# Expert row transposition moved from the tensor engine and PSUM to 32x32 Vector transposes, with quartered row loads and a permuted w1

A Trainium2 kernel in raw Bass, reviewed for correctness before it was run.

## The reference

~~~python
import numpy as np
import jax
import jax.numpy as jnp
def _softmax(x, axis=-1):
    return jax.nn.softmax(x, axis=axis)
def _gelu(x):
    return jax.nn.gelu(x, approximate=True)
def _silu(x):
    return jax.nn.silu(x)
def _sigmoid(x):
    return jax.nn.sigmoid(x)
def _layernorm(x, axis=-1, eps=1e-05):
    m = jnp.mean(x, axis=axis, keepdims=True)
    v = jnp.var(x, axis=axis, keepdims=True)
    return (x - m) / jnp.sqrt(v + eps)
def _scatter_add(tgt, idx, src, axis=0):
    return tgt.at[idx].add(src)
def _segment_sum(src, seg, n):
    return jax.ops.segment_sum(src, seg, n)
kernel_name = 'mk_prb_d2_jaxref_r4_730af6'
def setup_inputs(seed: int=0):
    np.random.seed(seed)
    _w = jnp.asarray
    def _L0_attn_setup():
        import jax, jax.numpy as jnp
        import numpy as np
        CHUNK = 32
        key = jax.random.key(seed)
        ks = jax.random.split(key, 7)
        B, T, D = (4, 2048, 256)
        s = 1.0 / np.sqrt(D)
        return {'x': jax.random.normal(ks[0], (B, T, D), jnp.float32), 'W_q': jax.random.normal(ks[1], (D, D), jnp.float32) * s, 'W_k': jax.random.normal(ks[2], (D, D), jnp.float32) * s, 'W_v': jax.random.normal(ks[3], (D, D), jnp.float32) * s, 'W_g': jax.random.normal(ks[4], (D, D), jnp.float32) * s, 'W_o': jax.random.normal(ks[5], (D, D), jnp.float32) * s, 'log_decay': jax.random.normal(ks[6], (D,), jnp.float32) * 0.1}
    _L0_attn_in = _L0_attn_setup()
    def _L0_ffn_setup():
        import jax, jax.numpy as jnp
        import numpy as np
        B, S, D = (4, 1024, 256)
        E, H = (16, 128)
        key = jax.random.key(seed)
        k0, k1, k2, k3 = jax.random.split(key, 4)
        std = 1.0 / np.sqrt(D)
        input_tensor = jax.random.normal(k0, (B, S, D), dtype=jnp.float32)
        expert_sel = jax.random.normal(k1, (E, D), dtype=jnp.float32) * std
        keys = jax.random.normal(k2, (E, D, H), dtype=jnp.float32) * std
        values = jax.random.normal(k3, (E, H, D), dtype=jnp.float32) * (1.0 / np.sqrt(E * H))
        return {'input_tensor': input_tensor, 'expert_sel': expert_sel, 'keys': keys, 'values': values}
    _L0_ffn_in = _L0_ffn_setup()
    def _L1_attn_setup():
        import jax, jax.numpy as jnp
        import numpy as np
        B, S, D, M, TOPK = (4, 512, 256, 4, 2)
        def _linear_scan(x_scan, a):
            def combine(c1, c2):
                a1, x1 = c1
                a2, x2 = c2
                return (a1 * a2, a2 * x1 + x2)
            _, h = jax.lax.associative_scan(combine, (a, x_scan), axis=-2)
            return h
        key = jax.random.key(seed)
        ks = jax.random.split(key, 8)
        s = 1.0 / np.sqrt(D)
        return {'x': jax.random.normal(ks[0], (B, S, D), jnp.float32), 'Wg': jax.random.uniform(ks[1], (M, D, D), jnp.float32, -s, s), 'bg': jax.random.uniform(ks[2], (M, D), jnp.float32, -s, s), 'Wv': jax.random.uniform(ks[3], (M, D, D), jnp.float32, -s, s), 'bv': jax.random.uniform(ks[4], (M, D), jnp.float32, -s, s), 'Wd': jax.random.uniform(ks[5], (M, D, D), jnp.float32, -s, s), 'bd': jnp.ones((M, D), jnp.float32), 'gate_W': jax.random.uniform(ks[6], (D, M), jnp.float32, -s, s)}
    _L1_attn_in = _L1_attn_setup()
    def _L1_ffn_setup():
        import jax, jax.numpy as jnp
        import numpy as np
        D_MODEL = 256
        D_FF = 1024
        NUM_EXPERTS = 8
        key = jax.random.key(seed)
        ks = jax.random.split(key, 8)
        scale_in = 1.0 / np.sqrt(D_MODEL)
        scale_ff = 1.0 / np.sqrt(D_FF)
        x = jax.random.normal(ks[0], (4, 512, D_MODEL), dtype=jnp.float32)
        gate_w = jax.random.uniform(ks[1], (NUM_EXPERTS, D_MODEL), jnp.float32, -scale_in, scale_in)
        gate_b = jax.random.uniform(ks[2], (NUM_EXPERTS,), jnp.float32, -scale_in, scale_in)
        expert_bias = jnp.zeros((NUM_EXPERTS,), dtype=jnp.float32)
        w1 = jax.random.uniform(ks[3], (NUM_EXPERTS, D_MODEL, D_FF), jnp.float32, -scale_in, scale_in)
        b1 = jax.random.uniform(ks[4], (NUM_EXPERTS, D_FF), jnp.float32, -scale_in, scale_in)
        w2 = jax.random.uniform(ks[5], (NUM_EXPERTS, D_FF, D_MODEL), jnp.float32, -scale_ff, scale_ff)
        b2 = jax.random.uniform(ks[6], (NUM_EXPERTS, D_MODEL), jnp.float32, -scale_ff, scale_ff)
        return {'x': x, 'gate_w': gate_w, 'gate_b': gate_b, 'expert_bias': expert_bias, 'w1': w1, 'b1': b1, 'w2': w2, 'b2': b2}
    _L1_ffn_in = _L1_ffn_setup()
    _d = {'L0_attn_x': _L0_attn_in['x'], 'L0_attn_W_q': _L0_attn_in['W_q'], 'L0_attn_W_k': _L0_attn_in['W_k'], 'L0_attn_W_v': _L0_attn_in['W_v'], 'L0_attn_W_g': _L0_attn_in['W_g'], 'L0_attn_W_o': _L0_attn_in['W_o'], 'L0_attn_log_decay': _L0_attn_in['log_decay'], 'L0_ffn_expert_sel': _L0_ffn_in['expert_sel'], 'L0_ffn_keys': _L0_ffn_in['keys'], 'L0_ffn_values': _L0_ffn_in['values'], 'L1_attn_Wg': _L1_attn_in['Wg'], 'L1_attn_bg': _L1_attn_in['bg'], 'L1_attn_Wv': _L1_attn_in['Wv'], 'L1_attn_bv': _L1_attn_in['bv'], 'L1_attn_Wd': _L1_attn_in['Wd'], 'L1_attn_bd': _L1_attn_in['bd'], 'L1_attn_gate_W': _L1_attn_in['gate_W'], 'L1_ffn_gate_w': _L1_ffn_in['gate_w'], 'L1_ffn_gate_b': _L1_ffn_in['gate_b'], 'L1_ffn_expert_bias': _L1_ffn_in['expert_bias'], 'L1_ffn_w1': _L1_ffn_in['w1'], 'L1_ffn_b1': _L1_ffn_in['b1'], 'L1_ffn_w2': _L1_ffn_in['w2'], 'L1_ffn_b2': _L1_ffn_in['b2']}
    _x0 = _d['L0_attn_x']
    _d['L0_attn_x'] = jax.random.normal(jax.random.fold_in(jax.random.key(seed), 1), (1, 4096, 256), dtype=_x0.dtype)
    del _x0
    return _d
def reference(L0_attn_x, L0_attn_W_q, L0_attn_W_k, L0_attn_W_v, L0_attn_W_g, L0_attn_W_o, L0_attn_log_decay, L0_ffn_expert_sel, L0_ffn_keys, L0_ffn_values, L1_attn_Wg, L1_attn_bg, L1_attn_Wv, L1_attn_bv, L1_attn_Wd, L1_attn_bd, L1_attn_gate_W, L1_ffn_gate_w, L1_ffn_gate_b, L1_ffn_expert_bias, L1_ffn_w1, L1_ffn_b1, L1_ffn_w2, L1_ffn_b2):
    def _L0_attn_ref(x, W_q, W_k, W_v, W_g, W_o, log_decay):
        import jax, jax.numpy as jnp
        import numpy as np
        CHUNK = 32
        B, T, D = x.shape
        C = CHUNK
        nc = T // C
        Q = x @ W_q.T
        K = x @ W_k.T
        V = x @ W_v.T
        decay = jax.lax.stop_gradient(jax.nn.sigmoid(log_decay[0]))
        pos = jnp.arange(C, dtype=x.dtype)
        diff = pos[:, None] - pos[None, :]
        mask = jnp.where(diff >= 0, decay ** diff, jnp.zeros((), x.dtype))
        Qc = Q.reshape(B, nc, C, D)
        Kc = K.reshape(B, nc, C, D)
        Vc = V.reshape(B, nc, C, D)
        S = jnp.einsum('bncd,bnkd->bnck', Qc, Kc) * mask
        O = jnp.einsum('bnck,bnkd->bncd', S, Vc).reshape(B, T, D)
        gate = jax.nn.sigmoid(x @ W_g.T)
        out = gate * O @ W_o.T + x
        return out
    def _L0_ffn_ref(input_tensor, expert_sel, keys, values):
        import jax, jax.numpy as jnp
        import numpy as np
        B, S, D = (4, 1024, 256)
        E, H = (16, 128)
        sel = jax.nn.sigmoid(jnp.einsum('bsd,ed->bse', input_tensor, expert_sel))
        scores = jax.nn.relu(jnp.einsum('bsd,edh->bseh', input_tensor, keys))
        out = jnp.einsum('bseh,ehv,bse->bsv', scores, values, sel)
        return out
    def _L1_attn_ref(x, Wg, bg, Wv, bv, Wd, bd, gate_W):
        import jax, jax.numpy as jnp
        import numpy as np
        B, S, D, M, TOPK = (4, 512, 256, 4, 2)
        def _linear_scan(x_scan, a):
            def combine(c1, c2):
                a1, x1 = c1
                a2, x2 = c2
                return (a1 * a2, a2 * x1 + x2)
            _, h = jax.lax.associative_scan(combine, (a, x_scan), axis=-2)
            return h
        gate_logits = jnp.einsum('bsd,dm->bsm', x, gate_W)
        top_vals, top_idx = jax.lax.top_k(gate_logits, TOPK)
        weights = jax.nn.softmax(top_vals, axis=-1)
        g = jnp.einsum('bsd,mde->mbse', x, Wg) + bg[:, None, None, :]
        v = jnp.einsum('bsd,mde->mbse', x, Wv) + bv[:, None, None, :]
        d = jnp.einsum('bsd,mde->mbse', x, Wd) + bd[:, None, None, :]
        x_scan = jax.nn.sigmoid(g) * jnp.tanh(v)
        a = 0.001 + 0.998 * jax.nn.sigmoid(d)
        h = _linear_scan(x_scan, a)
        comb = jnp.sum(jax.nn.one_hot(top_idx, M, dtype=x.dtype) * weights[..., None], axis=-2)
        return jnp.einsum('bsm,mbsd->bsd', comb, h)
    def _L1_ffn_ref(x, gate_w, gate_b, expert_bias, w1, b1, w2, b2):
        import jax, jax.numpy as jnp
        import numpy as np
        D_MODEL = 256
        D_FF = 1024
        NUM_EXPERTS = 8
        gate_logits = jnp.einsum('bsd,ed->bse', x, gate_w) + gate_b + expert_bias
        top_idx = jnp.argmax(gate_logits, axis=-1)
        out = jnp.zeros_like(x)
        for e in range(NUM_EXPERTS):
            mask = (top_idx == e)[..., None].astype(x.dtype)
            h = jax.nn.relu(jnp.einsum('bsd,df->bsf', x, w1[e]) + b1[e])
            y = jnp.einsum('bsf,fd->bsd', h, w2[e]) + b2[e]
            out = out + mask * y
        return out
    x = L0_attn_x
    xn = _layernorm(x, axis=-1)
    x = x + _L0_attn_ref(xn, L0_attn_W_q, L0_attn_W_k, L0_attn_W_v, L0_attn_W_g, L0_attn_W_o, L0_attn_log_decay) + _L0_ffn_ref(xn, L0_ffn_expert_sel, L0_ffn_keys, L0_ffn_values)
    xn = _layernorm(x, axis=-1)
    x = x + _L1_attn_ref(xn, L1_attn_Wg, L1_attn_bg, L1_attn_Wv, L1_attn_bv, L1_attn_Wd, L1_attn_bd, L1_attn_gate_W) + _L1_ffn_ref(xn, L1_ffn_gate_w, L1_ffn_gate_b, L1_ffn_expert_bias, L1_ffn_w1, L1_ffn_b1, L1_ffn_w2, L1_ffn_b2)
    return x
_drawn_inputs = setup_inputs
def setup_inputs(seed=0):
    import zlib
    import numpy as np
    out = dict(_drawn_inputs(seed))
    spreads = {'L1_attn_bd': (1.0, 0.6), 'L1_ffn_expert_bias': (0.0, 0.668)}
    factors = {'L0_ffn_expert_sel': 4.044,
     'L1_attn_Wg': 21.438,
     'L1_attn_bg': 200.0,
     'L1_attn_bv': 8.0,
     'L1_attn_Wd': 21.481,
     'L1_attn_gate_W': 3.233,
     'L1_ffn_gate_w': 2.777,
     'L1_ffn_gate_b': 8.0,
     'L1_ffn_w1': 3.189,
     'L1_ffn_b1': 43.356,
     'L1_ffn_b2': 33.162}
    for name, (base, spread) in spreads.items():
        noise = np.random.default_rng([zlib.crc32(name.encode()), seed]).standard_normal(out[name].shape)
        drawn = base * np.exp(spread * noise) if base else spread * noise
        out[name] = jnp.asarray(drawn.astype(out[name].dtype))
    for name, factor in factors.items():
        out[name] = (out[name] * factor).astype(out[name].dtype)
    return out
~~~

## The kernel before

This version passed the check below.

Parts that the change does not touch are left out, as marked.

~~~python
import numpy as np
import concourse.bass as bass
from concourse import mybir
F32 = mybir.dt.float32
F32R = mybir.dt.float32r
I32 = mybir.dt.int32
U32 = mybir.dt.uint32
ALU = mybir.AluOpType
ACT = mybir.ActivationFunctionType
AX = mybir.AxisListType
P = 128
T, D = 4096, 256
DC = D // P
GT = 512
GROUPS = T // GT
JT = GT // P
TILES = T // P
E0, H0 = 16, 128
M = 4
MC = M * DC
E1, F1 = 8, 1024
FJ = F1 // P
SLOT = 256
ST = SLOT // P
N_BIG, N_SMALL = T // SLOT, E1 - 1
NSLOT = N_BIG + N_SMALL
N_BLOCK = T // P + E1 - 1
ROUND = 3
N_ROUND = (NSLOT + 1) // ROUND
CHUNK = 32
NL = M + E1
VS = D + E0
EPS = 1e-5
XN_RING = 4
N_LATE = 6
N_STAGE = 4
N_WARM = 8
B_FIRST = 4
KB = 1024
def build(nc, a, out):
    base = (nc.sbuf_base + 31) // 32 * 32
    class Region:
        def __init__(self, start):
# ... lines 44 to 48 left out
    def sem(name):
        return nc.alloc_semaphore(name)
# ... lines 51 to 103 left out
    PW = {}
# ... lines 105 to 140 left out
    xs_b = rb("xs_b", [P, 2, GT], F32)
    h_b = rb("h_b", [P, 2, GT], F32)
    hw_b = rb("hw_b", [P, 2, GT], F32)
    rc = Region(at_bc)
    t32 = rc("t32", [P, FJ, SLOT], F32)
    eT_h = rc("eT_h", [P, FJ, SLOT], F32R)
    eT_l = rc("eT_l", [P, FJ, SLOT], F32R)
    sT_small = rc("sT_small", [P, DC, P], F32)
    rc.at = max(rc.at, rb.at)
    at_raw = rc.at
    raw1 = rc("raw1", [P, DC, F1], F32)
    raw2 = rc("raw2", [P, FJ, D], F32)
    rows = rc("rows", [P, ST, D], F32)
    sT_h = rc("sT_h", [P, DC, SLOT], F32R)
    sT_l = rc("sT_l", [P, DC, SLOT], F32R)
    y_sb = rc("y_sb", [P, ST, D], F32)
    b1c = rc("b1c", [P, ROUND, FJ], F32)
    b2b = rc("b2b", [P, D], F32)
    w1_h = rc("w1_h", [P, DC, F1], F32R)
    w1_l = rc("w1_l", [P, DC, F1], F32R)
    at_w2 = rc.at
    w2_h = rc("w2_h", [P, FJ, D], F32R)
    w2_l = rc("w2_l", [P, FJ, D], F32R)
    mix2 = mix_buffers(rc, "2", TILES - 2 * JT, TILES)
    w1_small = rc("w1_small", [P, DC, F1], F32)
    rl = Region(at_raw)
    first_y = rl("first_y", [P, B_FIRST - 1, JT, D], F32)
    late_y = rl("late_y", [P, GROUPS - B_FIRST + 1, JT, D], F32)
    late_x = rl("late_x", [P, GROUPS - B_FIRST, JT, D], F32)
    assert rl.at <= rc.at
    HALF = GT // 2
    xn1_r = Region(at_w2)("xn1_r", [P, XN_RING, JT, D], F32)
    rr = Region(at_raw)
    el = rr("el", [P, TILES, E1], F32)
    onehot = rr("onehot", [P, TILES, E1], F32)
    rt1 = rr("rt1", [P, TILES, E1], F32)
    w8 = rr("w8", [P, E1], F32)
    tot = rr("tot", [P, E1, TILES], F32)
# ... lines 179 to 200 left out
    assert rr.at - at_raw <= 16 * KB and end_a <= at_x1T + 8 * KB
    assert rc.at <= at_x1T and max(rb.at, at_raw + 16 * KB) <= at_post
    ps = nc.alloc_psum_tensor("ps", [P, 8, 512], F32)
    side2 = ps[:, 6:8, :]
    side4 = ps[:, 6:8, :].rearrange("p b (j d) -> p (b j) d", j=2)
    def yb(k, j):
        return ps[:, 2 + 2 * (k % 2) + j // 2, (j % 2) * D:(j % 2 + 1) * D]
    x1_d = nc.dram_tensor("x1_d", (GROUPS, P, JT, D), F32, kind="Internal").ap()
    xn1_d = nc.dram_tensor("xn1_d", (GROUPS, P, JT, D), F32, kind="Internal").ap()
    xT1_d = nc.dram_tensor("xT1_d", (GROUPS, 2, P, DC, GT), F32, kind="Internal").ap()
    wl_d = nc.dram_tensor("wl_d", (N_LATE, P, 2, DC, D), F32, kind="Internal").ap()
    comb_d = nc.dram_tensor("comb_d", (TILES, M, P), F32, kind="Internal").ap()
    xs_d = nc.dram_tensor("xs_d", (N_BLOCK * P, D), F32, kind="Internal").ap()
    y_d = nc.dram_tensor("y_d", (N_BLOCK * P, D), F32, kind="Internal").ap()
    x_v = a["x"][0].rearrange("(g j p) d -> g p j d", p=P, j=JT)
    out_v = out[0].rearrange("(g j p) d -> g p j d", p=P, j=JT)
    xs_v = xs_d.rearrange("(b p) d -> b p d", p=P)
    y_v = y_d.rearrange("(b p) d -> b p d", p=P)
    def cpo(w):
        return w.rearrange("(c p) o -> p c o", p=P)
    chunks = {}
    order = []
    def add_chunk(name, src, hi, lo):
        chunks[name] = (len(order), src, hi, lo)
        order.append(name)
    keys_v = cpo(a["keys"])
    vals_v = a["values"].rearrange("e h v -> h e v")
    for n in ("keys0", "v", "vals0", "qk", "g", "keys1", "vals1", "keys2", "vals2", "o", "keys3", "vals3"):
        if n.startswith("keys"):
            s = slice(int(n[4]) * 4 * H0, int(n[4]) * 4 * H0 + 4 * H0)
            add_chunk(n, keys_v[:, :, s], keys_h[:, :, s], keys_l[:, :, s])
        elif n.startswith("vals"):
# ... lines 233 to 283 left out
    O_STEP = 11
    USES = ["v01", "v23", "q", "g", "s", "t1", "lg", "o", "lt", "op", "t0", "t0b"]
    POST = ("t1", "lg", "lt")
    HI_USES = ["t1", "t0", "t0b"]
# ... lines 288 to 317 left out
    def t_hi(act, n, dst, src):
        act.wait_ge(side_full, n + 1)
        act.activation(dst, src, ACT.Copy).then_inc(side_hi, 1)
    def logits_T(act, n):
        act.wait_ge(side_full, n + 1)
        act.activation(lgT[0:2 * NL, :], ps[0:2 * NL, 6, :], ACT.Copy).then_inc(side_free, 1)
    def ln_stats(dve, x, st, bn, tiles=range(JT)):
        for j in tiles:
            dve.bn_stats(st[:, j, :], x[:, j, :]).then_inc(bn, 1)
    def ln_aggr(dve, st, mv, bn, mvs, g):
        wait_alone(dve, bn, JT * (g + 1))
        for j in range(JT):
            dve.bn_aggr(mv[:, j, :], st[:, j, :]).then_inc(mvs, 1)
    def ln_norm(dve, dst, x, mv, rs, rss, done, g, tiles=range(JT)):
        dve.wait_ge(rss, g + 1)
        for j in tiles:
            dve.tensor_scalar(out=dst[:, j, :], in0=x[:, j, :], scalar1=mv[:, j, 0:1],
                              scalar2=rs[:, j:j + 1], op0=ALU.subtract, op1=ALU.mult).then_inc(done, 1)
    def lo_of(dve, nh, dst, hi, src):
        dve.wait_ge(side_hi, nh + 1)
        dve.tensor_tensor(dst, src, hi.bitcast(F32), ALU.subtract).then_inc(side_free, 1)
    def ln1_stats(dve, g, tiles):
        if 0 in tiles:
# ... lines 341 to 347 left out
    def gate_logits(dve, g):
        dve.wait_ge(side_full, post_use(g, "lt")[0] + 1)
        parts = ps[:, 6, 0:JT * 2 * NL].rearrange("p (j h n) -> p j n h", j=JT, h=2)
        dve.tensor_reduce(logits[:, bass.ds(g * JT, JT), :], parts, AX.X, ALU.add).then_inc(side_free, 1)
    def transposes(pe, src, c):
        for j in range(JT):
# ... lines 354 to 392 left out
    def mixture_top(dve, link, mx):
# ... lines 394 to 397 left out
        link(dve.tensor_reduce(top[:, 1, :], cmp4[:], AX.X, ALU.add))
        dve.tensor_tensor(top[:, 3, :], top[:, 0, :], top[:, 1, :], ALU.subtract).then_inc(r_top, 1)
    def mixture_finish(dve, link, mx, part):
        n, rank, cmp4, top = mx["t1"] - mx["t0"], mx["rank"], mx["cmp4"], mx["top"]
# ... lines 402 to 452 left out
    xs_ok, a_ok, scan_ok, hst_a, hst_v, hw_ok, acc_ok = (
        sem(n) for n in ("xs_ok", "a_ok", "scan_ok", "hst_a", "hst_v", "hw_ok", "acc_ok"))
    fin_full, fin_sum, fin_ok, out_st = (sem(n) for n in ("fin_full", "fin_sum", "fin_ok", "out_st"))
    first_ok, first_st = sem("first_ok"), sem("first_st")
    y_in = [sem(f"y_in{g}") for g in range(B_FIRST - 1, GROUPS)]
    first_y_in = [sem(f"first_y_in{g}") for g in range(B_FIRST - 1)]
    late_x_in = [sem(f"late_x_in{g}") for g in range(B_FIRST, GROUPS)]
    r_io, r_v, r_ct, r_cs = sem("r_io"), sem("r_v"), sem("r_ct"), sem("r_cs")
    r_hot, r_cum, r_pos, r_slot = (sem(n) for n in ("r_hot", "r_cum", "r_pos", "r_slot"))
    xn_in = [sem(f"xn_in{b}") for b in range(XN_RING)]
    scat = [sem(f"scat{b}") for b in range(XN_RING)]
    b1_in, b2_in, rows_in, w1s_in = (sem(n) for n in ("b1_in", "b2_in", "rows_in", "w1s_in"))
    r1_in, r2_in = [sem(f"r1_in{h}") for h in (0, 1)], [sem(f"r2_in{h}") for h in (0, 1)]
    w1_hi, w1_lo, w2_hi, w2_lo = (sem(n) for n in ("w1_hi", "w1_lo", "w2_hi", "w2_lo"))
    T_full, sT_hi, sT_ok = sem("T_full"), sem("sT_hi"), sem("sT_ok")
    l1_full, t_ok, e_hi, e_ok, l2_part, ys_ok, y_st = (
        sem(n) for n in ("l1_full", "t_ok", "e_hi", "e_ok", "l2_part", "ys_ok", "y_st"))
    HALF1, HALF2 = F1 // 2, FJ // 2
    def rows_step(g):
        return {1: 5, 2: 3}.get(g, 2) if isinstance(g, int) else 2
    def mixed_on_dve(g):
        return isinstance(g, int) and g >= 2
    def final(g):
        return isinstance(g, int) and g == GROUPS - 1
    def last_step(g, i):
        return isinstance(g, int) and (g, i) == (GROUPS - 1, MC - 1)
    def blocks(r, k):
        r, k = r + k // ROUND, k % ROUND
        return (4 * r + ST * k, ST) if k < ST else (T // P + r, 1)
    def bigs(r, k):
        return ST * (r + k // ROUND) + min(k % ROUND, ST)
    def small(k):
        return k % ROUND == ST
    def bigs_left(r, k):
        return N_BIG - 1 - bigs(r, k) if isinstance(r, int) else N_BIG
    def every_slot(slot, eng):
# ... lines 489 to 493 left out
        for k in range(NSLOT - ROUND * (N_ROUND - 1)):
            slot(N_ROUND - 1, k)
    def left(r, k):
        return NSLOT - 1 - ROUND * r - k if isinstance(r, int) else NSLOT
    def late_sum(g):
# ... lines 499 to 502 left out
    with nc.Block("all") as block:
        FIRST_SPLITS = {0: ["g"], 1: ["keys1"], 2: ["vals1"], 3: ["keys2"], 4: ["vals2"], 5: ["o"],
# ... lines 505 to 507 left out
        FIRST_LOADS = ["v", "qk", "vals0"]
# ... lines 509 to 514 left out
        LATE_SPLITS = {2: ["l0"], 4: ["l1"], 6: ["l2"], 8: ["l3"], 10: ["l4"], 12: ["l5"]}
        LAST_SPLITS = {2: ["b00"], 4: ["b01"], 6: ["b02"], 8: ["b10"], 10: ["b11"], 12: ["b12"]}
# ... lines 517 to 568 left out
        def _(pool):
            pool.memset(ident[:], 0.0).then_inc(consts, 1)
            pool.memset(ones[:], 1.0).then_inc(consts, 1)
            pool.memset(tri[:], 1.0).then_inc(consts, 1)
# ... lines 573 to 633 left out
        def _(act):
            act.dma_start(x_in[:, 2:4, :], x_v[0][:, 2:4, :]).then_inc(x_ld, 16)
            act.dma_start(decay[:, 1:2], on_all(a["log_decay"][0:1])).then_inc(dec_in, 16)
            def split(name):
# ... lines 638 to 644 left out
                if name == "keys0":
                    hi, raw = other_keys(hi), other_keys(raw)
                act.activation(hi, raw, ACT.Copy).then_inc(w_hi, 1)
            def relu_hi(g, k, first):
                act.wait_ge(h_full, E0 * g + k + 1)
# ... lines 650 to 654 left out
            def values(g, half, first):
                n = use(g, "v01" if half == 0 else "v23", first)
                act.wait_ge(side_full, n + 1)
                act.activation(sel[:, 2 * half:2 * half + 2, :], side2[:, :, D:VS], ACT.Sigmoid).then_inc(sel_ok, 1)
                act.activation(v32[:, 2 * half:2 * half + 2, :], side2[:, :, 0:D], ACT.Copy).then_inc(side_free, 1)
            def body(g, first, last):
                splits = FIRST_SPLITS if first else LAST_SPLITS if last else late_splits(g)
# ... lines 662 to 673 left out
                for k in range(E0):
# ... lines 675 to 689 left out
                    if k == 3 and first:
                        act.wait_ge(small_in, 16 * 4)
                        act.activation(gw[:, :, 0, :], gw_raw[:], ACT.Copy).then_inc(gw_ready, 1)
                    if k == 2:
                        act.wait_ge(side_full, use(g, "g", first) + 1)
# ... lines 695 to 700 left out
                    if k == 7:
                        act.wait_ge(o_gate, g + 1)
                        act.activation(oT_h[:], sig_g[:], ACT.Copy).then_inc(o_hi, 1)
                    if k == O_STEP:
                        act.wait_ge(side_full, use(g, "op", first) + 1)
                        if not first:
                            act.wait_ge(acc23, N23 * (g - 1) + O_STEP + 2)
                        act.activation(otmp[:], side4[:, 2:4, :], ACT.Copy).then_inc(o_23, 1)
                    if k == 10 and last:
                        mixture_sigmoids(act, mix1, 1)
# ... lines 711 to 717 left out
            act.wait_ge(k0_in, 16)
            act.activation(expert0(keys_h), expert0(staged("keys0")), ACT.Copy).then_inc(k0_hi, 1)
            split("keys0")
            for c in range(DC):
# ... lines 722 to 731 left out
        def _(dve):
            linked = [0]
            RANK_AT = [5, 6, 7, 9]
# ... lines 735 to 738 left out
            def split(name):
# ... lines 740 to 742 left out
                if name == "keys0":
                    hi, lo, raw = other_keys(hi), other_keys(lo), other_keys(raw)
                dve.tensor_tensor(lo, raw, hi.bitcast(F32), ALU.subtract).then_inc(w_lo, 1)
            def xT_lo(nh, c):
                lo_of(dve, nh + c, xT_l[:, c, :], xT_h[:, c, :], ps[:, 6 + c, :])
            def relu_lo(g, k):
                dve.wait_ge(h_hi, E0 * g + k + 1)
                dve.scalar_tensor_tensor(out=hT_l[:, k % 2, :], in0=ps[:, k % 2, :], scalar=0.0,
                                         in1=hT_h[:, k % 2, :].bitcast(F32), op0=ALU.max,
                                         op1=ALU.subtract).then_inc(h_lo, 1)
            def decay_mask():
                dve.wait_ge(dec_s, 1)
# ... lines 755 to 757 left out
            def body(g, first, last):
# ... lines 759 to 770 left out
                for k in range(E0):
# ... lines 772 to 812 left out
                    if k == 8:
                        dve.wait_ge(o_hi, g + 1)
                        dve.tensor_tensor(oT_l[:], sig_g[:], oT_h[:].bitcast(F32), ALU.subtract).then_inc(side_free, 1)
                    if k == 5 and not last:
                        dve.wait_ge(x_ld, 16 * (g + 2))
# ... lines 818 to 835 left out
                    if k == 5 and first:
                        dve.wait_ge(gw_ready, 1)
                        dve.tensor_tensor(gw[:, :, 1, :], gw_raw[:], gw[:, :, 0, :].bitcast(F32), ALU.subtract).then_inc(gw_ready, 1)
                        dve.tensor_tensor(ebias[:], ebias[:], gate_b[:], ALU.add).then_inc(e_bias, 1)
                    if k == 5 and last:
# ... lines 841 to 855 left out
            dve.tensor_tensor(expert0(keys_l), expert0(staged("keys0")), expert0(keys_h).bitcast(F32),
                              ALU.subtract).then_inc(k0_lo, 1)
            ln_norm(dve, xn, x_in, mv0, rstd0, rs_a, xn0, 0, range(0, 2))
            ln_norm(dve, xn, x_in, mv0, rstd0, rs0, xn0, 0, range(2, 4))
# ... lines 860 to 1013 left out
        def _(sp):
            def load_x1T(g):
# ... lines 1016 to 1019 left out
                for part in (0, 1):
                    sp.dma_start(x1T[:, bass.ds(ring(g), 1), part, :, :].bitcast(F32),
                                 xT1_d[bass.ds(g, 1), part].rearrange("a p c t -> p a c t")).then_inc(x1T_in, 16)
            def load_comb(g):
                if not zero(g):
# ... lines 1025 to 1030 left out
            def body(g, last=False):
# ... lines 1032 to 1034 left out
                if not zero(g):
                    wait_alone(sp, fin_ok, g)
                    if g >= B_FIRST:
                        sp.dma_start(out_v[g - 1], late_sum(g - 1)).then_inc(out_st, 16)
# ... lines 1039 to 1075 left out
            def raw1_half(nb, h, e):
# ... lines 1077 to 1079 left out
                sp.dma_start(raw1[:, :, f],
                             a["w1"][bass.ds(e, 1), h].rearrange("a p c f -> p (a c) f")).then_inc(r1_in[h], 16)
            def load_w1_small(r, e):
                if not zero(r):
                    wait_alone(sp, l1_full, FJ // 2 * ROUND * r)
                for h in (0, 1):
                    sp.dma_start(w1_small[:, :, h * HALF1:(h + 1) * HALF1],
                                 a["w1"][bass.ds(e, 1), h].rearrange("a p c f -> p (a c) f")).then_inc(w1s_in, 16)
            def raw2_half(n, h, e):
                if not zero(n):
                    wait_alone(sp, w2_lo, 2 * (n - 1) + h + 1)
                j = slice(h * HALF2, (h + 1) * HALF2)
                sp.dma_start(raw2[:, j, :],
                             a["w2"][bass.ds(e, 1), h].rearrange("a p j d -> p (a j) d")).then_inc(r2_in[h], 16)
            def load_rows(r, k):
                n = ROUND * r + k
                if not zero(n):
                    wait_alone(sp, T_full, n)
                b, st = blocks(r, k)
                sp.dma_start(rows[:, 0:st, :], xs_v[bass.ds(b, st)].rearrange("b p d -> p b d")).then_inc(rows_in, 16)
            def load_b1(n, k, e):
                if not (isinstance(n, int) and n < ROUND):
                    wait_alone(sp, t_ok, FJ * (n - ROUND + 1))
                if not zero(n):
                    wait_alone(sp, b1_in, 16 * n)
                sp.dma_start(b1c[:, k % ROUND, :], a["b1"][bass.ds(e, 1)].rearrange("a p j -> p (a j)")).then_inc(b1_in, 16)
            def store_y(r, k):
                wait_alone(sp, ys_ok, ROUND * r + k + 1)
                b, st = blocks(r, k)
                sp.dma_start(y_v[bass.ds(b, st)].rearrange("b p d -> p b d"), y_sb[:, 0:st, :]).then_inc(y_st, 16)
            def load_b2(e):
                sp.dma_start(b2b[:], a["b2"][bass.ds(e, 1)].to_broadcast((P, D))).then_inc(b2_in, 16)
            ahead = {}
            def expert_at(r, o):
# ... lines 1114 to 1163 left out
            for g in range(B_FIRST - 1):
                sp.wait_ge(first_ok, g + 1)
                sp.dma_start(out_v[g], first_res[g]).then_inc(first_st, 16)
            sp.wait_ge(fin_ok, GROUPS)
            sp.dma_start(out_v[GROUPS - 1][:, 0:2, :], late_sum(GROUPS - 1)[:, 0:2, :]).then_inc(out_st, 16)
            sp.wait_ge(first_st, 16 * (B_FIRST - 1))
            sp.wait_ge(out_st, 16 * (GROUPS - B_FIRST + 2))
        @block.tensor
        def _(pe):
# ... lines 1173 to 1189 left out
            def last_rows():
                g = GROUPS - 1
                pe.wait_ge(fin_ok, g)
                pe.wait_ge(acc_ok, 6 * g + 4)
                pe.wait_ge(hw_ok, MC * g + MC - 1)
# ... lines 1195 to 1201 left out
            def to_rows(g):
                if zero(g):
                    pe.wait_ge(r_pos, 1)
                else:
                    pe.wait_ge(fin_ok, g)
                for c in range(DC):
                    pe.wait_ge(acc_ok, 6 * (g + 1) - DC + 1 + c)
# ... lines 1209 to 1211 left out
            def body(g):
                pe.wait_ge(x1T_in, 32 * (g + 1))
                for i in range(1 if zero(g) else 0, MC):
# ... lines 1215 to 1225 left out
                    if zero(g) and i == 4:
                        post_logits(pe, GROUPS - 1)
                    if zero(g) and i == 5:
                        post_rows(pe, GROUPS - 1)
                    if isinstance(g, int) and (g, i) == (1, 0):
                        pe.wait_ge(side_free, post_use(GROUPS - 1, "lt")[2])
                        pe.wait_ge(r_hot, 2)
                        hot = onehot[:].rearrange("p t e -> p (t e)")
                        pe.matmul(ps[:, 7, 0:256], tri[:], hot, start=True, stop=True)
                        pe.matmul(ps[:, 7, 256:512], ones[:], hot, start=True, stop=True).then_inc(r_cum, 1)
                    if i == rows_step(g) and not zero(g):
                        to_rows(g - 1)
                    if i == MC - 3 and isinstance(g, int) and g == B_FIRST - 1:
                        pe.wait_ge(fin_ok, g)
                        rows_T(0, 0)
            def rows_T(r, k):
                n, (_, st) = ROUND * r + k, blocks(r, k)
                pe.wait_ge(rows_in, 16 * (n + 1))
                if not zero(n):
                    pe.wait_ge(sT_ok, n)
                for c in range(DC):
                    for i in range(st):
                        last_mm = pe.transpose(ps[:, 6, (c * st + i) * P:(c * st + i + 1) * P],
                                               rows[:, i, c * P:(c + 1) * P], ident[:])
                last_mm.then_inc(T_full, 1)
            def slot(r, k):
                n, (_, st) = ROUND * r + k, blocks(r, k)
                W = st * P
                pe.wait_ge(sT_ok, n + 1)
                for q in range(FJ // 2):
                    if not zero(n):
                        pe.wait_ge(t_ok, FJ * (n - 1) + 2 * q + 2)
                    elif q == 3:
                        pe.wait_ge(act_g, 3 * MC * B_FIRST)
                    if q in (0, 2):
                        if small(k):
                            pe.wait_ge(w1s_in, 32 * (r + 1))
                        else:
                            pe.wait_ge(w1_lo, 2 * bigs(r, k) + 1 + q // 2)
                    for j in (2 * q, 2 * q + 1):
                        f = slice(j * P, (j + 1) * P)
                        for c in range(DC):
                            if small(k):
                                last_mm = pe.matmul(ps[:, q, (j % 2) * W:(j % 2 + 1) * W], w1_small[:, c, f],
                                                    sT_small[:, c, :], start=c == 0, stop=c == DC - 1)
                                continue
                            last_mm = mm3(pe, ps[:, q, (j % 2) * W:(j % 2 + 1) * W], w1_h[:, c, f], w1_l[:, c, f],
                                          sT_h[:, c, 0:W], sT_l[:, c, 0:W], c == 0, c == DC - 1)
                    last_mm.then_inc(l1_full, 1)
                if left(r, k) > 0:
                    rows_T(r, k + 1)
                if not zero(n):
                    pe.wait_ge(ys_ok, n)
                for j in range(FJ):
                    if j % 2 == 0:
                        pe.wait_ge(e_ok, FJ // 2 * n + j // 2 + 1)
                    if j in (0, HALF2):
                        pe.wait_ge(w2_lo, 2 * n + 1 + j // HALF2)
                    for i in range(st):
                        t = slice(i * P, (i + 1) * P)
                        dst = ps[:, 4 + i, 0:D]
                        pe.matmul(dst, eT_h[:, j, t], w2_h[:, j, :], start=j == 0, stop=False)
                        pe.matmul(dst, eT_h[:, j, t], w2_l[:, j, :], start=False, stop=False)
# ... lines 1289 to 1302 left out
        def _(act):
            def step(g, i):
# ... lines 1305 to 1326 left out
                if i >= 2 and not final(g):
                    act.activation(hstate[:, i - 2:i - 1], h_b[:, i % 2, GT - 1:GT], ACT.Copy).then_inc(hst_a, 1)
                act.wait_ge(act_g, 3 * n + 3)
                act.activation(a_b[:, i % 2, :], act_o[:, i % 2, 2, :], ACT.Copy, scale=0.998,
                               bias=0.001).then_inc(a_ok, 1)
            def w1_half(nb, n, h):
                act.wait_ge(r1_in[h], 16 * (nb + 1))
                if not zero(nb):
                    act.wait_ge(l1_full, FJ // 2 * n + 2 * (h + 1))
                f = slice(h * HALF1, (h + 1) * HALF1)
                act.activation(w1_h[:, :, f], raw1[:, :, f], ACT.Copy).then_inc(w1_hi, 1)
            def w2_half(s, h):
                act.wait_ge(r2_in[h], 16 * (s + 1))
                if not zero(s):
                    act.wait_ge(l2_part, 2 * (s - 1) + h + 1)
                j = slice(h * HALF2, (h + 1) * HALF2)
                act.activation(w2_h[:, j, :], raw2[:, j, :], ACT.Copy).then_inc(w2_hi, 1)
            def rows_hi(r, k):
                n, (_, st) = ROUND * r + k, blocks(r, k)
                act.wait_ge(T_full, n + 1)
                turned = ps[:, 6, 0:DC * st * P].rearrange("p (c t) -> p c t", c=DC)
                if small(k):
                    act.activation(sT_small[:], turned, ACT.Copy).then_inc(sT_ok, 1)
                else:
                    act.activation(sT_h[:], turned, ACT.Copy).then_inc(sT_hi, 1)
            def relu(n, k, q, W):
                act.wait_ge(l1_full, FJ // 2 * n + q + 1)
                if q == 0:
                    act.wait_ge(b1_in, 16 * (n + 1))
                if not zero(n):
                    act.wait_ge(e_ok, FJ // 2 * (n - 1) + q + 1)
                elif q == 0:
                    act.wait_ge(xs_ok, MC * B_FIRST)
                for j in (2 * q, 2 * q + 1):
                    act.activation(t32[:, j, 0:W], ps[:, q, (j % 2) * W:(j % 2 + 1) * W], ACT.Relu,
                                   bias=b1c[:, k, j:j + 1]).then_inc(t_ok, 1)
            def round_e(n, q, W):
                act.wait_ge(t_ok, FJ * n + 2 * (q + 1))
                if zero(n) and q == 0:
                    act.wait_ge(scan_ok, MC * B_FIRST)
                j = slice(2 * q, 2 * q + 2)
                act.activation(eT_h[:, j, 0:W], t32[:, j, 0:W], ACT.Copy).then_inc(e_hi, 1)
            def slot(r, k):
                n, (_, st) = ROUND * r + k, blocks(r, k)
                if not zero(n):
                    w2_half(n, 1)
                for q in range(FJ // 2):
                    relu(n, k, q, st * P)
                    round_e(n, q, st * P)
                    if zero(n) and q == 1:
                        w2_half(n, 1)
                    if q == 1 and not small(k) and bigs_left(r, k) > 0:
                        w1_half(bigs(r, k) + 1, n, 0)
                if left(r, k) > 0:
                    rows_hi(r, k + 1)
                    if not small(k) and bigs_left(r, k) > 0:
                        w1_half(bigs(r, k) + 1, n, 1)
                    w2_half(n + 1, 0)
                if left(r, k) == 0:
                    mixture_sigmoids(act, mix2, 2)
                    act.wait_ge(r_ct, 1)
                    mixture_copy(act, mix2, 7).then_inc(r_cs, 1)
            g = GROUPS - 1
            for i in range(MC):
                step(0, i)
                if i == 2:
                    act.wait_ge(xT1_st, 1 + 32 * g)
# ... lines 1394 to 1409 left out
            for i in range(MC):
                step(GROUPS - 1, i)
            act.wait_ge(fin_ok, GROUPS + 1)
            act.dma_start(out_v[GROUPS - 1][:, 2:4, :], late_sum(GROUPS - 1)[:, 2:4, :]).then_inc(out_st, 16)
        @block.gpsimd
        def _(pool):
# ... lines 1416 to 1443 left out
            SCATTER_AT = [(1, 3), (1, 5), (1, 7), (2, 0), (2, 1), (2, 2), (2, 4), (2, 6)]
# ... lines 1445 to 1479 left out
        def _(dve):
# ... lines 1481 to 1583 left out
            LATE_ADDS = {(4, 3): [3], (4, 6): [4], (5, 4): [0], (5, 5): [5], (5, 7): [6], (6, 4): [1], (6, 5): [2],
# ... lines 1585 to 1627 left out
            def total(g):
                if g < B_FIRST:
                    dve.wait_ge(x1b_in, 16 * (g + 1))
                if g < B_FIRST - 1:
                    if zero(g):
                        dve.wait_ge(comb_st, 16)
                    dve.wait_ge(fin_full, g + 1)
                    dve.tensor_tensor(first_res[g], side4, x1_b[:], ALU.add).then_inc(fin_ok, 1)
                    return
                dve.wait_ge(fin_sum, g - B_FIRST + 2)
                y = late_sum(g)
                if g == GROUPS - 1:
                    for half in (0, 1):
                        j = slice(2 * half, 2 * half + 2)
                        dve.wait_ge(fin_full, g + 1 + half)
                        dve.tensor_tensor(y[:, j, :], side4[:, j, :], y[:, j, :], ALU.add).then_inc(fin_ok, 1)
                    return
                dve.wait_ge(fin_full, g + 1)
                dve.tensor_tensor(y, side4, y, ALU.add).then_inc(fin_ok, 1)
            def w1_half(nb, h):
                dve.wait_ge(w1_hi, 2 * nb + h + 1)
                f = slice(h * HALF1, (h + 1) * HALF1)
                dve.tensor_tensor(w1_l[:, :, f], raw1[:, :, f], w1_h[:, :, f].bitcast(F32), ALU.subtract).then_inc(w1_lo, 1)
            def rows_lo(r, k):
                dve.wait_ge(sT_hi, bigs(r, k) + 1)
                dve.tensor_tensor(sT_l[:], ps[:, 6, :].rearrange("p (c t) -> p c t", c=DC), sT_h[:].bitcast(F32),
                                  ALU.subtract).then_inc(sT_ok, 1)
            def w2_half(s, h):
                dve.wait_ge(w2_hi, 2 * s + h + 1)
                j = slice(h * HALF2, (h + 1) * HALF2)
                dve.tensor_tensor(w2_l[:, j, :], raw2[:, j, :], w2_h[:, j, :].bitcast(F32), ALU.subtract).then_inc(w2_lo, 1)
            def low_e(n, q, W):
                dve.wait_ge(e_hi, FJ // 2 * n + q + 1)
                j = slice(2 * q, 2 * q + 2)
                dve.tensor_tensor(eT_l[:, j, 0:W], t32[:, j, 0:W], eT_h[:, j, 0:W].bitcast(F32),
                                  ALU.subtract).then_inc(e_ok, 1)
            def rows_out(r, k):
                n, (_, st) = ROUND * r + k, blocks(r, k)
                dve.wait_ge(l2_part, 2 * (n + 1))
                dve.wait_ge(b2_in, 16 * (n + 1))
                if not zero(n):
                    dve.wait_ge(y_st, 16 * n)
                dve.tensor_tensor(y_sb[:, 0:st, :], ps[:, 4:4 + st, 0:D], b2b[:].unsqueeze(1).to_broadcast((P, st, D)),
                                  ALU.add).then_inc(ys_ok, 1)
            def mixture_pieces(slots_left):
                if slots_left == 1:
                    for j in range(M):
                        mixture_rank(dve, link, mix2, j)
                    mixture_top(dve, link, mix2)
                else:
                    mixture_finish(dve, link, mix2, 2)
            def slot(r, k):
                n, (_, st) = ROUND * r + k, blocks(r, k)
                if not zero(n):
                    rows_out(*((r, k - 1) if k else (r - 1, ROUND - 1)))
                if not zero(n):
                    w2_half(n, 1)
                for q in range(FJ // 2):
                    low_e(n, q, st * P)
                    if zero(n) and q == 1:
                        w2_half(n, 1)
                    if q == 1 and not small(k) and bigs_left(r, k) > 0:
                        w1_half(bigs(r, k) + 1, 0)
                if left(r, k) > 0:
                    if not small(k + 1):
                        rows_lo(r, k + 1)
                    if not small(k) and bigs_left(r, k) > 0:
                        w1_half(bigs(r, k) + 1, 1)
                    w2_half(n + 1, 0)
                if left(r, k) < 2:
                    mixture_pieces(left(r, k))
            g = GROUPS - 1
            for tiles in (range(0, 2), range(2, 4)):
# ... lines 1701 to 1714 left out
            for g in range(1, B_FIRST):
                for i in range(MC):
                    step(g, i)
                    if (g, i) == (1, 0):
                        count_blocks()
                    if (g, i) == (1, 1):
                        row_positions()
                    if (g, i) == (2, 1):
                        expert_table()
                    if i == rows_step(g) + 1:
                        total(g - 1)
                    if g == B_FIRST - 1 and i in (4, 6):
                        w1_half(0, (i - 4) // 2)
                    if g == B_FIRST - 1 and i == MC - 3:
                        rows_lo(0, 0)
            w2_half(0, 0)
            every_slot(slot, dve)
            rows_out(N_ROUND - 1, NSLOT - 1 - ROUND * (N_ROUND - 1))
            for g in range(B_FIRST, GROUPS):
                for i in range(MC):
                    step(g, i)
                    for f in LATE_ADDS.get((g, i), []):
                        add_y(f)
                    if i == rows_step(g) + 1:
                        total(g - 1)
            total(g)
def kernel(**inputs):
# ... lines 1742 to 1746 left out
    host = {
        "x": c(i["L0_attn_x"]),
        "wqk": c(np.stack([i["L0_attn_W_q"], i["L0_attn_W_k"]])),
        "wg": c(i["L0_attn_W_g"].T),
        "wv": c(np.concatenate([i["L0_attn_W_v"].T, i["L0_ffn_expert_sel"].T], axis=1)),
        "wo": c(i["L0_attn_W_o"].T),
        "log_decay": c(i["L0_attn_log_decay"]),
        "keys": c(np.transpose(i["L0_ffn_keys"], (1, 0, 2)).reshape(D, E0 * H0)),
        "values": c(i["L0_ffn_values"]),
        "wgvd": c(np.stack([i["L1_attn_Wg"], i["L1_attn_Wv"], i["L1_attn_Wd"]])),
        "scan_bias": c(np.stack([i["L1_attn_bg"], i["L1_attn_bv"], i["L1_attn_bd"]]).reshape(3, MC, P).transpose(2, 0, 1)),
        "gates": c(np.concatenate([i["L1_attn_gate_W"], i["L1_ffn_gate_w"].T], axis=1)),
        "gate_b": c(i["L1_ffn_gate_b"]),
        "expert_bias": c(i["L1_ffn_expert_bias"]),
        "w1": c(i["L1_ffn_w1"].reshape(E1, DC, P, 2, F1 // 2).transpose(0, 3, 2, 1, 4)),
        "b1": c(i["L1_ffn_b1"].reshape(E1, FJ, P).transpose(0, 2, 1)),
        "w2": c(i["L1_ffn_w2"].reshape(E1, 2, FJ // 2, P, D).transpose(0, 1, 3, 2, 4)),
        "b2": c(i["L1_ffn_b2"]),
    }
    nc = bacc.Bacc("TRN2", target_bir_lowering=False, num_devices=1)
    aps = {n: nc.dram_tensor(n, v.shape, mybir.dt.from_np(v.dtype), kind="ExternalInput").ap() for n, v in host.items()}
    out = nc.dram_tensor("out", (1, T, D), F32, kind="ExternalOutput").ap()
    build(nc, aps, out)
    r = run_bass_kernel_spmd(nc, [host], core_ids=[0])
    return r.results[0]["out"]
~~~

## The change

The routed rows of the expert FFN no longer pass through PE transposes and PSUM bank 6. Four DMAs place each 64-column quarter of the rows on its own 32 partitions, and one Vector 32x32 block transpose then gives the contraction layout directly in SBUF. The host permutes `w1` in the same way, so the contraction order still agrees. This frees PE time, a PSUM bank and one ScalarE copy per small slot.

~~~diff
--- before.py
+++ after.py
@@ -27,8 +27,9 @@
 N_BLOCK = T // P + E1 - 1
 ROUND = 3
 N_ROUND = (NSLOT + 1) // ROUND
 CHUNK = 32
+Q32 = 32
 NL = M + E1
 VS = D + E0
 EPS = 1e-5
 XN_RING = 4
@@ -149,9 +150,9 @@
     rc.at = max(rc.at, rb.at)
     at_raw = rc.at
     raw1 = rc("raw1", [P, DC, F1], F32)
     raw2 = rc("raw2", [P, FJ, D], F32)
-    rows = rc("rows", [P, ST, D], F32)
+    rows = rc("rows", [P, ST * P // Q32, DC * Q32], F32)
     sT_h = rc("sT_h", [P, DC, SLOT], F32R)
     sT_l = rc("sT_l", [P, DC, SLOT], F32R)
     y_sb = rc("y_sb", [P, ST, D], F32)
     b1c = rc("b1c", [P, ROUND, FJ], F32)
@@ -162,8 +163,9 @@
     w2_h = rc("w2_h", [P, FJ, D], F32R)
     w2_l = rc("w2_l", [P, FJ, D], F32R)
     mix2 = mix_buffers(rc, "2", TILES - 2 * JT, TILES)
     w1_small = rc("w1_small", [P, DC, F1], F32)
+    sT32 = rc("sT32", [P, DC, SLOT], F32)
     rl = Region(at_raw)
     first_y = rl("first_y", [P, B_FIRST - 1, JT, D], F32)
     late_y = rl("late_y", [P, GROUPS - B_FIRST + 1, JT, D], F32)
     late_x = rl("late_x", [P, GROUPS - B_FIRST, JT, D], F32)
@@ -213,9 +215,9 @@
     xs_d = nc.dram_tensor("xs_d", (N_BLOCK * P, D), F32, kind="Internal").ap()
     y_d = nc.dram_tensor("y_d", (N_BLOCK * P, D), F32, kind="Internal").ap()
     x_v = a["x"][0].rearrange("(g j p) d -> g p j d", p=P, j=JT)
     out_v = out[0].rearrange("(g j p) d -> g p j d", p=P, j=JT)
-    xs_v = xs_d.rearrange("(b p) d -> b p d", p=P)
+    xs_q = xs_d.rearrange("(g r) (b k) -> b r g k", r=Q32, b=P // Q32)
     y_v = y_d.rearrange("(b p) d -> b p d", p=P)
     def cpo(w):
         return w.rearrange("(c p) o -> p c o", p=P)
     chunks = {}
@@ -463,9 +465,9 @@
     scat = [sem(f"scat{b}") for b in range(XN_RING)]
     b1_in, b2_in, rows_in, w1s_in = (sem(n) for n in ("b1_in", "b2_in", "rows_in", "w1s_in"))
     r1_in, r2_in = [sem(f"r1_in{h}") for h in (0, 1)], [sem(f"r2_in{h}") for h in (0, 1)]
     w1_hi, w1_lo, w2_hi, w2_lo = (sem(n) for n in ("w1_hi", "w1_lo", "w2_hi", "w2_lo"))
-    T_full, sT_hi, sT_ok = sem("T_full"), sem("sT_hi"), sem("sT_ok")
+    turned, sT_hi, sT_ok = sem("turned"), sem("sT_hi"), sem("sT_ok")
     l1_full, t_ok, e_hi, e_ok, l2_part, ys_ok, y_st = (
         sem(n) for n in ("l1_full", "t_ok", "e_hi", "e_ok", "l2_part", "ys_ok", "y_st"))
     HALF1, HALF2 = F1 // 2, FJ // 2
     def rows_step(g):
@@ -1093,11 +1095,15 @@
                              a["w2"][bass.ds(e, 1), h].rearrange("a p j d -> p (a j) d")).then_inc(r2_in[h], 16)
             def load_rows(r, k):
                 n = ROUND * r + k
                 if not zero(n):
-                    wait_alone(sp, T_full, n)
+                    wait_alone(sp, turned, n)
                 b, st = blocks(r, k)
-                sp.dma_start(rows[:, 0:st, :], xs_v[bass.ds(b, st)].rearrange("b p d -> p b d")).then_inc(rows_in, 16)
+                n_q = P // Q32
+                for q in range(n_q):
+                    quarter = slice(q * Q32, (q + 1) * Q32)
+                    sp.dma_start(rows[quarter, 0:st * n_q, :],
+                                 xs_q[q][:, bass.ds(b * n_q, st * n_q), :]).then_inc(rows_in, 16)
             def load_b1(n, k, e):
                 if not (isinstance(n, int) and n < ROUND):
                     wait_alone(sp, t_ok, FJ * (n - ROUND + 1))
                 if not zero(n):
@@ -1234,25 +1240,15 @@
                         pe.matmul(ps[:, 7, 0:256], tri[:], hot, start=True, stop=True)
                         pe.matmul(ps[:, 7, 256:512], ones[:], hot, start=True, stop=True).then_inc(r_cum, 1)
                     if i == rows_step(g) and not zero(g):
                         to_rows(g - 1)
-                    if i == MC - 3 and isinstance(g, int) and g == B_FIRST - 1:
-                        pe.wait_ge(fin_ok, g)
-                        rows_T(0, 0)
-            def rows_T(r, k):
-                n, (_, st) = ROUND * r + k, blocks(r, k)
-                pe.wait_ge(rows_in, 16 * (n + 1))
-                if not zero(n):
-                    pe.wait_ge(sT_ok, n)
-                for c in range(DC):
-                    for i in range(st):
-                        last_mm = pe.transpose(ps[:, 6, (c * st + i) * P:(c * st + i + 1) * P],
-                                               rows[:, i, c * P:(c + 1) * P], ident[:])
-                last_mm.then_inc(T_full, 1)
             def slot(r, k):
                 n, (_, st) = ROUND * r + k, blocks(r, k)
                 W = st * P
-                pe.wait_ge(sT_ok, n + 1)
+                if small(k):
+                    pe.wait_ge(turned, n + 1)
+                else:
+                    pe.wait_ge(sT_ok, bigs(r, k) + 1)
                 for q in range(FJ // 2):
                     if not zero(n):
                         pe.wait_ge(t_ok, FJ * (n - 1) + 2 * q + 2)
                     elif q == 3:
@@ -1271,10 +1267,8 @@
                                 continue
                             last_mm = mm3(pe, ps[:, q, (j % 2) * W:(j % 2 + 1) * W], w1_h[:, c, f], w1_l[:, c, f],
                                           sT_h[:, c, 0:W], sT_l[:, c, 0:W], c == 0, c == DC - 1)
                     last_mm.then_inc(l1_full, 1)
-                if left(r, k) > 0:
-                    rows_T(r, k + 1)
                 if not zero(n):
                     pe.wait_ge(ys_ok, n)
                 for j in range(FJ):
                     if j % 2 == 0:
@@ -1341,15 +1335,10 @@
                     act.wait_ge(l2_part, 2 * (s - 1) + h + 1)
                 j = slice(h * HALF2, (h + 1) * HALF2)
                 act.activation(w2_h[:, j, :], raw2[:, j, :], ACT.Copy).then_inc(w2_hi, 1)
             def rows_hi(r, k):
-                n, (_, st) = ROUND * r + k, blocks(r, k)
-                act.wait_ge(T_full, n + 1)
-                turned = ps[:, 6, 0:DC * st * P].rearrange("p (c t) -> p c t", c=DC)
-                if small(k):
-                    act.activation(sT_small[:], turned, ACT.Copy).then_inc(sT_ok, 1)
-                else:
-                    act.activation(sT_h[:], turned, ACT.Copy).then_inc(sT_hi, 1)
+                act.wait_ge(turned, ROUND * r + k + 1)
+                act.activation(sT_h[:], sT32[:], ACT.Copy).then_inc(sT_hi, 1)
             def relu(n, k, q, W):
                 act.wait_ge(l1_full, FJ // 2 * n + q + 1)
                 if q == 0:
                     act.wait_ge(b1_in, 16 * (n + 1))
@@ -1377,9 +1366,10 @@
                         w2_half(n, 1)
                     if q == 1 and not small(k) and bigs_left(r, k) > 0:
                         w1_half(bigs(r, k) + 1, n, 0)
                 if left(r, k) > 0:
-                    rows_hi(r, k + 1)
+                    if not small(k + 1):
+                        rows_hi(r, k + 1)
                     if not small(k) and bigs_left(r, k) > 0:
                         w1_half(bigs(r, k) + 1, n, 1)
                     w2_half(n + 1, 0)
                 if left(r, k) == 0:
@@ -1647,12 +1637,18 @@
             def w1_half(nb, h):
                 dve.wait_ge(w1_hi, 2 * nb + h + 1)
                 f = slice(h * HALF1, (h + 1) * HALF1)
                 dve.tensor_tensor(w1_l[:, :, f], raw1[:, :, f], w1_h[:, :, f].bitcast(F32), ALU.subtract).then_inc(w1_lo, 1)
+            def turn_rows(r, k):
+                n, (_, st) = ROUND * r + k, blocks(r, k)
+                dve.wait_ge(rows_in, 16 * (P // Q32) * (n + 1))
+                dst = sT_small if small(k) else sT32
+                dve.transpose(dst[:].rearrange("p c (g r) -> p g c r", r=Q32),
+                              rows[:, 0:st * P // Q32, :].rearrange("p g (c a) -> p g c a", c=DC)).then_inc(turned, 1)
             def rows_lo(r, k):
+                dve.wait_ge(turned, ROUND * r + k + 1)
                 dve.wait_ge(sT_hi, bigs(r, k) + 1)
-                dve.tensor_tensor(sT_l[:], ps[:, 6, :].rearrange("p (c t) -> p c t", c=DC), sT_h[:].bitcast(F32),
-                                  ALU.subtract).then_inc(sT_ok, 1)
+                dve.tensor_tensor(sT_l[:], sT32[:], sT_h[:].bitcast(F32), ALU.subtract).then_inc(sT_ok, 1)
             def w2_half(s, h):
                 dve.wait_ge(w2_hi, 2 * s + h + 1)
                 j = slice(h * HALF2, (h + 1) * HALF2)
                 dve.tensor_tensor(w2_l[:, j, :], raw2[:, j, :], w2_h[:, j, :].bitcast(F32), ALU.subtract).then_inc(w2_lo, 1)
@@ -1681,8 +1677,10 @@
                 if not zero(n):
                     rows_out(*((r, k - 1) if k else (r - 1, ROUND - 1)))
                 if not zero(n):
                     w2_half(n, 1)
+                if left(r, k) > 0:
+                    turn_rows(r, k + 1)
                 for q in range(FJ // 2):
                     low_e(n, q, st * P)
                     if zero(n) and q == 1:
                         w2_half(n, 1)
@@ -1724,8 +1722,10 @@
                     if i == rows_step(g) + 1:
                         total(g - 1)
                     if g == B_FIRST - 1 and i in (4, 6):
                         w1_half(0, (i - 4) // 2)
+                    if g == B_FIRST - 1 and i == MC - 4:
+                        turn_rows(0, 0)
                     if g == B_FIRST - 1 and i == MC - 3:
                         rows_lo(0, 0)
             w2_half(0, 0)
             every_slot(slot, dve)
@@ -1757,9 +1757,10 @@
         "scan_bias": c(np.stack([i["L1_attn_bg"], i["L1_attn_bv"], i["L1_attn_bd"]]).reshape(3, MC, P).transpose(2, 0, 1)),
         "gates": c(np.concatenate([i["L1_attn_gate_W"], i["L1_ffn_gate_w"].T], axis=1)),
         "gate_b": c(i["L1_ffn_gate_b"]),
         "expert_bias": c(i["L1_ffn_expert_bias"]),
-        "w1": c(i["L1_ffn_w1"].reshape(E1, DC, P, 2, F1 // 2).transpose(0, 3, 2, 1, 4)),
+        "w1": c(i["L1_ffn_w1"].reshape(E1, P // Q32, DC, Q32, 2, F1 // 2).transpose(0, 4, 1, 3, 2, 5)
+                .reshape(E1, 2, P, DC, F1 // 2)),
         "b1": c(i["L1_ffn_b1"].reshape(E1, FJ, P).transpose(0, 2, 1)),
         "w2": c(i["L1_ffn_w2"].reshape(E1, 2, FJ // 2, P, D).transpose(0, 1, 3, 2, 4)),
         "b2": c(i["L1_ffn_b2"]),
     }
~~~

## The check

The check is the build for the chip, then a run in the instruction-level simulator with its race detector on. The run must end, and the outputs must be finite and agree with the reference within bounds. The ways it can end:

A. it passes
B. a data race: two accesses to the same memory (SBUF, PSUM or DRAM) that nothing orders, a PSUM bank conflict among them
C. a semaphore race: a wait that different increments can meet, or an increment or clear that is not ordered with a wait and can change what the wait sees
D. deadlock or hang: instructions wait on each other for ever, whether the build finds the cycle, the simulator stops, or the run times out
E. NaN or inf turns up in an output or on the way
F. wrong values: finite, but they differ from the reference by more than the check allows
G. a read of memory that was never written or still holds another tile's data, or an access out of bounds
H. the build refuses the kernel: no space, an operand or instruction that the hardware rules do not allow, or a check of the builder such as low-precision accumulation
I. the chip stops the program with an error

## The review, before the run

**Layout.** `xs_q` gives `rows[32q+r, g, k] = xs[32g+r, 64q+k]`. The block transpose over `(g, c)` gives `sT[32q+a, c, 32g+r] = xs[32g+r, 64q+32c+a]`. The host reshape `(E1, 4, DC, 32, 2, 512)` with transpose `(0,4,1,3,2,5)` puts feature `64q+32c+a` at partition `32q+a`, chunk `c`. The two agree. `raw1` and `w1_small` both load from this `w1`.

**Shapes.** `ST*P//Q32` is 8 and `DC*Q32` is 64, so `rows` stays at 2 KiB per partition. A small slot uses 4 groups, matching `sT_small`; a big one uses 8, matching `sT32`. The largest block start is 38, so the slice ends at 152+4=156, the extent of `g`. The Trainium skill's page "VectorE: DVE Perf Modes" describes the transpose as independent 32x32 blocks, which is what is needed.

**Counts.**
- `rows_in` rises by 64 per slot and the wait is `16 * (P // Q32) * (n + 1)`, so all four DMAs are required.
- The next load waits `turned >= n`, which follows that wait, so two slots' increments do not mix.
- `turned` rises once in the prologue and once for each slot with a successor: 23 in all.
- `sT_ok` now rises only for big slots. PE waits `bigs(r, k) + 1` there and `turned, n + 1` for small ones. `bigs` gives 0, 1, then 2 at (1,0), which is right.

**Reuse of sT_h and sT_l.** The old PE transpose came after the slot's first-layer matmuls and protected both buffers. `turned` now comes earlier. However, ACT reaches `rows_hi` only after `relu` at q=3 has waited `l1_full >= 4n+4`. DVE reaches `rows_lo` only after `low_e` at q=3. Both therefore follow PE's last read.

**sT32.** `rows_lo` waits `turned` for the same-engine read after write. ACT's read precedes the next transpose through DVE's own wait on `sT_hi`. The remaining hazard is `rows_lo(r,0)` reading `sT32` before `turn_rows(r,1)` writes it. Both run on the in-order Vector queue, but no semaphore lies between them. A later write should not overtake an earlier read there.

**sT_small.** It is rewritten three slots later. By then DVE has passed every `low_e` of the small slot, so PE's reads are over. Its first write, in slot (0,1), follows the four scan groups through the waits of slot 0.

**PSUM.** Bank 6 is no longer used by the slots. `to_rows(3)` still waits `fin_ok` for itself. Slot 0 keeps `sT_ok >= 1` and the `act_g` wait at q=3. Later slots keep `t_ok` and `ys_ok`.

**Order of engines, the least trusted place.** DVE slot n now blocks on `rows_in` for slot n+1 before its `low_e` and `w1_half` work. If SP queued that load behind a `raw1_half` that waits on slot n's own `w1_half` work, or behind `raw2_half(1, 1)` at slot 0, which also waits on later DVE work, there would be a cycle. SP's slot body is not shown. `load_rows(n+1)` needs only `turned >= n+1`, met in DVE slot n-1. An SP order that prefetches rows early, at the head of slot n or during slot n-1, closes safely. `turn_rows(0, 0)` at i=4 precedes `rows_lo(0, 0)` at i=5 and should be ahead of ACT's first `rows_hi`.

**Space.** `sT32` adds 2 KiB after `w1_small`, and `rc.at <= at_x1T` must still hold. Offsets aliased by `rl`, `rr` and `xn1_r` do not move. The margin cannot be computed from the visible lines.

**Numerics.** The transpose moves fp32 bits exactly. The high/low split keeps its form, now reading SBUF in place of PSUM. The padding rows read are the same as before.

**Build.** A four-byte transpose with three free dimensions is the other unproven point.

Chances: A 63%, B 9%, C 2%, D 10%, E 1%, F 3%, G 2%, H 9%, I 1%.

Forecast: A

## The result

The version failed with a data race.

~~~text
RaceCondition: Single-core race (core 0)
WRITE(sT32_157) without proper synchronization with prior op READ(sT32_157) which is DVE instruction #896, but this WRITE is only synchronized with DVE instructions through #895.
Prior Instruction I-9118 : DVE TensorTensor wait:S[sT_hi]>=3 out=[dt.float32r@sT_l_143_set:[[512, 128], [1, 512]]] in=[dt.float32@sT32_157_set:[[512, 128], [1, 512]], dt.float32@sT_h_142_set:[[512, 128], [1, 512]]] op=AluOpType.subtract  update:S[sT_ok]++1
Current Instruction I-9157 : DVE StreamTranspose wait:S[rows_in]>=R[DVE_tmp_9154] out=[dt.float32@sT32_157_set:[[512, 128], [32, 8], [256, 2], [1, 32]]] in=[dt.float32@rows_141_set:[[512, 128], [1, 512]]]  update:S[turned]++1
~~~

## The repair

A later version passed the same check. Against the failing version:

~~~diff
--- before.py
+++ after.py
@@ -1636,18 +1636,20 @@
                 dve.tensor_tensor(y, side4, y, ALU.add).then_inc(fin_ok, 1)
             def w1_half(nb, h):
                 dve.wait_ge(w1_hi, 2 * nb + h + 1)
                 f = slice(h * HALF1, (h + 1) * HALF1)
                 dve.tensor_tensor(w1_l[:, :, f], raw1[:, :, f], w1_h[:, :, f].bitcast(F32), ALU.subtract).then_inc(w1_lo, 1)
             def turn_rows(r, k):
                 n, (_, st) = ROUND * r + k, blocks(r, k)
                 dve.wait_ge(rows_in, 16 * (P // Q32) * (n + 1))
                 dst = sT_small if small(k) else sT32
+                if not small(k) and not zero(n):
+                    dve.wait_ge(sT_ok, bigs(r, k))
                 dve.transpose(dst[:].rearrange("p c (g r) -> p g c r", r=Q32),
                               rows[:, 0:st * P // Q32, :].rearrange("p g (c a) -> p g c a", c=DC)).then_inc(turned, 1)
             def rows_lo(r, k):
                 dve.wait_ge(turned, ROUND * r + k + 1)
                 dve.wait_ge(sT_hi, bigs(r, k) + 1)
                 dve.tensor_tensor(sT_l[:], sT32[:], sT_h[:].bitcast(F32), ALU.subtract).then_inc(sT_ok, 1)
             def w2_half(s, h):
                 dve.wait_ge(w2_hi, 2 * s + h + 1)
                 j = slice(h * HALF2, (h + 1) * HALF2)
~~~

## Why

**The two instructions.** The prior operation subtracts with `sT32` as an input, so it is the `rows_lo` tensor_tensor. Its wait `sT_hi>=3` comes from `bigs(r, k) + 1`, so `bigs` is 2. That is `rows_lo(0, 3)`, called from slot (0, 2) and preparing slot (1, 0). The current operation writes eight groups by two chunks of `sT32`. Its wait value is a register, so `r` is not a constant there. The next big transpose in code order is `turn_rows(r, 1)` in DVE slot (1, 0).

**Why nothing orders them.** From the read to the write, DVE executes in this order:
- `rows_lo(0, 3)`, which reads `sT32` and raises `sT_ok` to 3
- `w2_half(3, 0)`, waiting `w2_hi >= 7`
- `rows_out` of slot (0, 2), waiting `l2_part >= 6`, `b2_in` and `y_st`
- `w2_half(3, 1)`, waiting `w2_hi >= 8`
- `turn_rows(1, 1)`, waiting `rows_in`

None of the visible waits depends on the third `sT_ok`. Slot (0, 2) is small, so PE waits `turned` there. PE first needs `sT_ok >= 3` in slot (1, 0), and DVE first meets results of that slot at its `low_e`, which stands after `turn_rows`.

What DVE does learn comes through `l2_part >= 6`. PE reaches that after `e_ok` up to 12, whose last increment is `low_e(2, 3)`. That subtraction stands directly before `rows_lo(0, 3)`: it ends the `q` loop, and `rows_lo` is the next call. This fits the message: ordered through #895, read at #896.

The pair that crosses a small slot is safe. `rows_lo(0, 1)` raises `sT_ok` to 2, PE waits for 2 in slot (0, 1), and DVE's `low_e` there depends on PE before `turn_rows(0, 3)` overwrites the buffer.

**Where the wait went.** The earlier kernel had the rows in PSUM, and PE wrote them. `rows_T` guarded the overwrite with `pe.wait_ge(sT_ok, n)` before its transposes. The change deleted `rows_T` and gave the write to DVE, the same engine that runs `rows_lo`. No wait replaced the deleted one.

**The repair.** It adds, before the transpose, `if not small(k) and not zero(n):` and `dve.wait_ge(sT_ok, bigs(r, k))`. For (1, 1), `bigs` is 3, so DVE waits for exactly the increment printed on the prior instruction. Only `rows_lo` raises `sT_ok`, once per big slot and in order, so the value cannot be met by another increment. The awaited instruction stands earlier on the same queue, so the wait adds no cycle.

The guard skips small slots, which write `sT_small`, and slot 0, which has no earlier reader. ACT's read of `sT32` needs no new wait, since `rows_lo` has already waited for `sT_hi`. This orders the read before the write; it does not merely hide the pair from the checker. The repair has no other lines, and that version passed.

**Not settled.** `rows_lo(0, 0)` and `turn_rows(0, 1)` are an earlier pair of the same kind, and were not the pair reported. Scan-step lines that are left out may order it. The new wait covers it in any case.

## On a chip

No harm on a chip is shown. The Trainium skill's page "VectorE: DVE Perf Modes" reports stale data without a semaphore for a same-engine read after a write, whereas this is a write after a read, on a strict first-in-first-out queue with other Vector instructions in between. That the chip would give right values is an inference from this; no chip run is shown.

## The review in hindsight

The review found the exact pair: "The remaining hazard is `rows_lo(r,0)` reading `sT32` before `turn_rows(r,1)` writes it." It also saw that "no semaphore lies between them". It then closed the point with "A later write should not overtake an earlier read there", gave B 9% and forecast A.

The unchecked assumption was that queue order counts as ordering. The check includes a race detector, so the question was whether a semaphore path exists, not whether the hardware would overtake.

Two things in the code pointed to that. The diff deletes `pe.wait_ge(sT_ok, n)`, which guarded the matching overwrite, of PSUM bank 6, when PE was the writer. `ln_aggr` waits on `bn`, which DVE itself raises, so there, for a read after a write, this kernel does not rely on DVE queue order. Following `l2_part >= 6` back to `low_e(2, 3)` would have shown DVE's knowledge ending one instruction before the read.

The layout, the `rows_in` counts and the reuse of `sT_h` and `sT_l` were argued soundly, and the later version passed with them unchanged.

## What to carry to other kernels

When a change moves a buffer's writer from one engine to another, list the waits deleted with the old writer and find each one's replacement, the write-after-read wait included. Here the race detector wanted a semaphore path between two Vector instructions on one queue that touch the same buffer, even though the earlier one only reads it. Check that path at each place in the slot pattern: here a small slot in between closed it for one pair, while two adjacent big slots left it open.
